# A change to a kernel

A Trainium2 kernel in raw Bass. Each change is traced through the code before it is run; then its result is given, and at the end why.

## The inputs

From the reference program:

~~~python
kernel_name = 'mk_decoder_preln_d2_seqx_r4_1bd807'
~~~

The reference program's inputs, by name, type and shape:

~~~text
x: float32 [8, 256, 256]
ctx_1024: float32 [8, 77, 256]
mask_1x1xSxS2_fk1: float32 [1, 1, 256, 77]
L0_attn_w_qkv: float32 [768, 256]
L0_attn_b_qkv: float32 [768]
L0_attn_qn_w: float32 [16]
L0_attn_kn_w: float32 [16]
L0_attn_w_proj: float32 [256, 256]
L0_attn_b_proj: float32 [256]
L0_xattn_Wq: float32 [256, 256]
L0_xattn_Wk: float32 [256, 256]
L0_xattn_Wv: float32 [256, 256]
L0_xattn_gq: float32 [16]
L0_xattn_bq: float32 [16]
L0_xattn_gk: float32 [16]
L0_xattn_bk: float32 [16]
L0_xattn_Wo: float32 [256, 256]
L0_xattn_bo: float32 [256]
L0_ffn_centroids: float32 [16, 256]
L0_ffn_expert_biases: float32 [16]
L0_ffn_Wr: float32 [16, 256, 256]
L0_ffn_br: float32 [16, 256]
L0_ffn_Ws: float32 [2, 256, 256]
L0_ffn_bs: float32 [2, 256]
L1_attn_Wq: float32 [256, 256]
L1_attn_bq: float32 [256]
L1_attn_Wk: float32 [256, 256]
L1_attn_bk: float32 [256]
L1_attn_Wv: float32 [256, 256]
L1_attn_bv: float32 [256]
L1_attn_Wo: float32 [256, 256]
L1_attn_bo: float32 [256]
L1_attn_head_mask: float32 [16]
L1_xattn_wq_w: float32 [256, 256]
L1_xattn_wq_b: float32 [256]
L1_xattn_wk_w: float32 [256, 256]
L1_xattn_wk_b: float32 [256]
L1_xattn_wv_w: float32 [256, 256]
L1_xattn_wv_b: float32 [256]
L1_xattn_dense_w: float32 [256, 256]
L1_xattn_dense_b: float32 [256]
L1_ffn_sim_matrix: float32 [256, 8]
L1_ffn_gates: float32 [8]
L1_ffn_q_proj: float32 [8, 256, 128]
L1_ffn_k_proj: float32 [8, 256, 128]
L1_ffn_v_proj: float32 [8, 256, 128]
L1_ffn_o_proj: float32 [8, 128, 256]
~~~

## The kernel

This version passes the check below. Parts that the changes do not touch are left out, as marked.

~~~python
import numpy as np
from contextlib import ExitStack, contextmanager
import concourse.bass as bass
from concourse import mybir
fp32 = mybir.dt.float32
bf16 = mybir.dt.bfloat16
ALU = mybir.AluOpType
ACT = mybir.ActivationFunctionType
AX = mybir.AxisListType
B, S, C = 8, 256, 256
SK = 77
H, DH = 16, 16
P = 128
T = B * S // P
PARTS = 6
LN_EPS = 1e-5
RMS_EPS = 1e-6
SCALE = DH ** -0.5
N_ROUTED = 16
N_ATTN = 8
TILES_OF = (slice(0, 1), slice(1, 3))
# ... lines 22 to 27 stand in the diff
        self.sem = sem
        self.per_batch = per_batch
        self.opening = opening
    def after(self, b, n):
        value = b * self.per_batch + n + self.opening
        assert isinstance(value, int) or value.min_val > 0
        return value
# ... lines 35 to 44 left out
def at(i, n=1):
    if isinstance(i, int):
        return slice(i, i + n)
    return bass.ds(i, n)
def self_attention(nc, shared, name, wqkv, bqkv, wo, qk_gain, at_end=None):
    x = shared.x
    with ExitStack() as ctx:
# ... lines 52 to 71 left out
        parts = [sb(f"parts_{n}", [P, 2 * H, PARTS, DH], bf16) for n in "qk"]
        stacks = [[sb(f"stack_{n}{u}", [P, H, S], bf16) for n in "qk"] for u in range(2)]
# ... lines 74 to 93 left out
        rstd_done = signal("rstd_done", 1)
# ... lines 95 to 99 left out
        qk_done = signal("qk_done", 2)
        v_done = signal("v_done", 1)
# ... lines 102 to 111 left out
        stack_in_psum = signal("stack_in_psum", 8)
        k_stack_done = signal("k_stack_done", 4)
        q_stack_done = signal("q_stack_done", 4)
# ... lines 115 to 119 left out
        max_t_done = signal("max_t_done", 1)
# ... lines 121 to 124 left out
        den_done = signal("den_done", 2)
        log_done = signal("log_done", 2)
        recip_done = signal("recip_done", 2)
        attn_done = signal("attn_done", 2)
        out_in_psum = signal("out_in_psum", 1)
        x_done = signal("x_done", 1, opening=1)
        ones_done = signal("ones_done", 4)
# ... lines 132 to 142 stand in the diff
                nc.gpsimd.tensor_scalar(var_eps[:, :], mean_var[:, :, 1], LN_EPS, None, ALU.add).then_inc(var_done.sem, 1)
                pool.wait_ge(var_done.sem, var_done.after(b, 1))
                nc.gpsimd.tensor_tensor(rstd[:, :], var_eps[:, :], shared.neg_half[:, 0:2], ALU.pow).then_inc(rstd_done.sem, 1)
            def split(b):
                for n in range(2):
                    pool.wait_ge(high_done.sem, high_done.after(b, n + 1))
                    high = parts[n][:, :, (0, 2)[n], :]
                    nc.gpsimd.tensor_tensor(rest[:, n], qk[:, n], high, ALU.subtract).then_inc(rest_done.sem, 1)
                for n in range(2):
                    pool.wait_ge(middle_done.sem, middle_done.after(b, n + 1))
# ... lines 153 to 162 stand in the diff
            split(B - 1)
            if at_end:
                at_end(pool)
        @block.sync
        def _(sp):
            def max_row(b, u):
                sp.wait_ge(max_t_done.sem, max_t_done.after(b, 1))
                for part in range(2):
                    row = PARTS * DH + part
                    sp.dma_start(stacks[u][0][row:row + 1], neg_max_t[part * H:(part + 1) * H, :]).then_inc(max_row_done.sem, 16)
# ... lines 173 to 175 left out
            sp.wait_ge(max_row_done.sem, max_row_done.after(B - 1, 32))
        @block.tensor
        def _(pe):
            def project(b):
                pe.wait_ge(xn_done.sem, xn_done.after(b, 2))
                for t in range(2):
                    for c in range(2):
# ... lines 183 to 188 stand in the diff
                                                wqkv[:, c, 0:2 * C], start=(c == 0), stop=(c == 1))
                    last.then_inc(qk_in_psum.sem, 1)
            def values(b):
                for t in range(2):
                    for c in range(2):
                        last = nc.tensor.matmul(v_bank[:, t, :], xn_t[:, c, t * P:(t + 1) * P],
                                                wqkv[:, c, 2 * C:3 * C], start=(c == 0), stop=(c == 1))
                last.then_inc(v_in_psum.sem, 1)
            def stack(b, u):
                for n in range(8):
# ... lines 199 to 202 left out
                    for h in range(4):
                        for t in range(2):
                            src = parts[which][:, t * H + 4 * (n % 4) + h].rearrange("p a d -> p (a d)")
                            last = nc.tensor.transpose(stack_bank(n)[0:PARTS * DH, h, t * P:(t + 1) * P], src, shared.ident_bf[:, :])
                    last.then_inc(stack_in_psum.sem, 1)
            def maxima(b, u, h):
                q, k = stacks[u]
                if h == 0:
                    pe.wait_ge(q_stack_done.sem, q_stack_done.after(b, 4))
                    pe.wait_ge(k_stack_done.sem, k_stack_done.after(b, 4))
                    pe.wait_ge(max_t_done.sem, max_t_done.after(b, 0))
                if h == 1:
                    pe.wait_ge(v_done.sem, v_done.after(b, 1))
                if h >= 2:
                    pe.wait_ge(max_done.sem, max_done.after(b, h - 1))
                for t in range(2):
                    last = nc.tensor.matmul(max_bank[h % 2][:, t, :], q[0:PARTS * DH, h, t * P:(t + 1) * P],
                                            k[0:PARTS * DH, h, :], start=True, stop=True)
                last.then_inc(max_in_psum.sem, 1)
            def max_transposed(b):
                pe.wait_ge(max_parts_done.sem, max_parts_done.after(b, 1))
                for t in range(2):
                    last = nc.tensor.transpose(neg_max_bank[0:2 * H, t * P:(t + 1) * P],
                                               neg_max_parts[:, t].rearrange("p a h -> p (a h)"), shared.ident_bf[:, :])
                last.then_inc(max_t_in_psum.sem, 1)
            def scores(b, u, p, left):
                q, k = stacks[u]
                if p == 0:
                    pe.wait_ge(max_row_done.sem, max_row_done.after(b, 32))
                    pe.wait_ge(q_stack_done.sem, q_stack_done.after(b, 4 * (1 + min(left, 1))))
                    pe.wait_ge(probs_done.sem, probs_done.after(b, 0))
                if p == 1:
                    pe.wait_ge(qk_done.sem, qk_done.after(b, 2 * (1 + min(left, 2))))
                if p >= 2:
                    pe.wait_ge(probs_done.sem, probs_done.after(b, p - 1))
                rows = PARTS * DH + 2
# ... lines 239 to 243 left out
            def weigh(b, u, g):
                if g % 2 == 0 and g == 0:
                    pe.wait_ge(v_done.sem, v_done.after(b, 1))
# ... lines 247 to 250 left out
                        last = nc.tensor.matmul(work_bank[g // 2][32 * j:32 * j + 32, g % 2, :], v[u][:, kt, h, :],
                                                probs[:, (h // 2) % 4, h % 2, kt, :], start=(kt == 0), stop=(kt == 1))
                last.then_inc(attn_in_psum.sem, 1)
            def output(b):
                pe.wait_ge(attn_done.sem, attn_done.after(b, 2))
                for t in range(2):
                    for g in range(4):
# ... lines 258 to 276 stand in the diff
                    pe.wait_ge(probs_done.sem, probs_done.after(b, H // 2))
                    values(b + 2)
# ... lines 279 to 308 stand in the diff
                act.wait_ge(xn_t_in_psum.sem, xn_t_in_psum.after(b, 1))
                nc.scalar.activation(xn_t[:, :, :], xn_bank[:, :, :], ACT.Copy).then_inc(xn_t_done.sem, 1)
            def square(b):
                act.wait_ge(qk_done.sem, qk_done.after(b, 2))
                nc.scalar.activation(qk_sq[:, :], qk[:, :], ACT.Square).then_inc(sq_done.sem, 1)
            def head_rms(b):
                act.wait_ge(ms_done.sem, ms_done.after(b, 1))
                nc.scalar.activation(head_ln[:, :], head_ms[:, :], ACT.Ln, bias=shared.rms_eps[:, :], scale=1.0 / DH).then_inc(ln_ms_done.sem, 1)
                act.wait_ge(ln_ms_done.sem, ln_ms_done.after(b, 1))
                nc.scalar.activation(head_rs[:, :], head_ln[:, :], ACT.Exp, scale=-0.5).then_inc(head_rs_done.sem, 1)
            def high(b):
                if qk_gain is not None:
                    act.wait_ge(qk_scaled.sem, qk_scaled.after(b, 1))
                    act.wait_ge(q_gained.sem, q_gained.after(b, 1))
                else:
                    act.wait_ge(qk_done.sem, qk_done.after(b, 2))
# ... lines 325 to 328 left out
            def stack_k(b, u):
                for n in range(4):
                    act.wait_ge(stack_in_psum.sem, stack_in_psum.after(b, n + 1))
                    nc.scalar.activation(stacks[u][1][0:PARTS * DH, 4 * n:4 * n + 4, :], stack_bank(n)[0:PARTS * DH], ACT.Copy)\
                        .then_inc(k_stack_done.sem, 1)
            def max_transposed(b):
                act.wait_ge(max_t_in_psum.sem, max_t_in_psum.after(b, 1))
                nc.scalar.activation(neg_max_t[:, :], neg_max_bank[0:2 * H, :], ACT.Copy).then_inc(max_t_done.sem, 1)
            def reciprocal(b, pair):
                act.wait_ge(den_done.sem, den_done.after(b, pair + 1))
# ... lines 339 to 351 stand in the diff
                for p in range(H // 2):
                    act.wait_ge(scores_in_psum.sem, scores_in_psum.after(b, p + 1))
                    if p >= 4:
                        act.wait_ge(attn_in_psum.sem, attn_in_psum.after(b, p // 2 - 1))
                    nc.scalar.activation(probs[:, p % 4], prob_bank[p % 2][:, :], ACT.Exp, scale=SCALE).then_inc(probs_done.sem, 1)
                    if left >= 2 and p == 1 and qk_gain is not None:
                        head_rms(b + 2)
                    if left >= 2 and p == 3:
                        high(b + 2)
                    if p == 6:
                        reciprocal(b, 0)
                reciprocal(b, 1)
                if left >= 2:
                    stack_k(b + 2, u)
                if left >= 1:
# ... lines 367 to 376 stand in the diff
            for b in range(B - 4, B):
                batch(b, b % 2, min(3, B - 1 - b))
        @block.vector
        def _(dve):
            def moments(b):
                for t in range(2):
                    nc.vector.bn_stats(stats[:, t], x[:, at(2 * b + t), :]).then_inc(stats_done.sem, 1)
                for t in range(2):
                    dve.wait_ge(stats_done.sem, stats_done.after(b, t + 1))
                    wait_apart(dve)
                    nc.vector.bn_aggr(mean_var[:, t], stats[:, t]).then_inc(moments_done.sem, 1)
            def normalise(b):
                dve.wait_ge(rstd_done.sem, rstd_done.after(b, 1))
                dve.wait_ge(moments_done.sem, moments_done.after(b, 2))
                dve.wait_ge(xn_t_in_psum.sem, xn_t_in_psum.after(b, 0))
                for t in range(2):
                    nc.vector.tensor_scalar(xn[:, t], x[:, at(2 * b + t), :], mean_var[:, t, 0:1], rstd[:, t:t + 1],
                                            ALU.subtract, ALU.mult).then_inc(xn_done.sem, 1)
            def projected(b):
                for t in range(2):
                    dve.wait_ge(qk_in_psum.sem, qk_in_psum.after(b, t + 1))
                    nc.vector.tensor_tensor(qk[:, :, t * H:(t + 1) * H, :],
                                            prob_bank[1][:, t].rearrange("p a (h d) -> p a h d", d=DH),
                                            bqkv[:, 0:2 * C].rearrange("p (a h d) -> p a h d", a=2, d=DH), ALU.add).then_inc(qk_done.sem, 1)
            def values(b, u):
                dve.wait_ge(v_in_psum.sem, v_in_psum.after(b, 1))
                bias = bqkv[:, 2 * C:3 * C].rearrange("p (h d) -> p h d", d=DH).unsqueeze(1).broadcast_to([P, 2, H, DH])
                nc.vector.tensor_tensor(v[u][:, :, :, 0:DH], v_bank[:, :, :].rearrange("p t (h d) -> p t h d", d=DH), bias, ALU.add)\
                    .then_inc(v_done.sem, 1)
            def head_ms_sum(b):
                dve.wait_ge(sq_done.sem, sq_done.after(b, 1))
                nc.vector.tensor_reduce(head_ms[:, :], qk_sq[:, :].rearrange("p a h d -> p (a h) d"), AX.X, ALU.add).then_inc(ms_done.sem, 1)
            def head_rms(b):
# ... lines 410 to 414 left out
                nc.vector.tensor_tensor(qk[:, 0], qk[:, 0], qk_gain[:, :].unsqueeze(1).broadcast_to([P, 2 * H, DH]), ALU.mult)\
                    .then_inc(q_gained.sem, 1)
            def middle(b):
                for n in range(2):
                    dve.wait_ge(rest_done.sem, rest_done.after(b, n + 1))
                    first, step = ((3, 2), (0, 5))[n]
                    nc.vector.tensor_copy(parts[n][:, :, first:6:step, :], rest[:, n].unsqueeze(2).broadcast_to([P, 2 * H, 2, DH]))\
                        .then_inc(middle_done.sem, 1)
            def stack_q(b, u):
                for n in range(4):
                    dve.wait_ge(stack_in_psum.sem, stack_in_psum.after(b, n + 5))
                    nc.vector.tensor_copy(stacks[u][0][0:PARTS * DH, 4 * n:4 * n + 4, :], stack_bank(4 + n)[0:PARTS * DH])\
                        .then_inc(q_stack_done.sem, 1)
# ... lines 428 to 438 left out
                wait_apart(dve)
                nc.vector.stream_shuffle(den[:, pair], work_bank[pair][:, :, :], [DH] * 32).then_inc(den_done.sem, 1)
            def divide(b, pair):
                dve.wait_ge(recip_done.sem, recip_done.after(b, pair + 1))
                nc.vector.tensor_tensor(attn[:, pair], work_bank[pair][:, :, :], den[:, pair], ALU.mult).then_inc(attn_done.sem, 1)
            def residual(b):
# ... lines 445 to 464 stand in the diff
                    if left >= 2 and qk_gain is not None:
                        if p == 0:
# ... lines 467 to 472 stand in the diff
                        middle(b + 2)
                    if p == 5:
# ... lines 475 to 480 stand in the diff
                if left >= 2:
                    values(b + 2, u)
# ... lines 483 to 504 stand in the diff
    with ExitStack() as ctx:
        def sb(n, shape, dt=fp32):
            return ctx.enter_context(nc.sbuf_tensor(f"{name}_{n}", shape, dt))
        def ps(n, shape, dt=fp32):
            return ctx.enter_context(nc.psum_tensor(f"{name}_{n}", shape, dt))
        signals = []
# ... lines 511 to 527 left out
        parts = [sb("parts_q", [P, 2 * H, PARTS, DH], bf16), sb("parts_k", [P, H, PARTS, DH], bf16)]
        q_stack = sb("q_stack", [PARTS * DH, H, S], bf16)
        k_stack = sb("k_stack", [PARTS * DH, H, SK], bf16)
# ... lines 531 to 548 left out
        rstd_done = signal("rstd_done", 1)
# ... lines 550 to 555 left out
        qk_done = signal("qk_done", 2)
        v_done = signal("v_done", 1)
# ... lines 558 to 589 left out
        qk_ready = qk_done if masked else normed
# ... lines 591 to 605 left out
        def _(pool):
# ... lines 607 to 611 left out
            def normalise(b):
                pool.wait_ge(moments_done.sem, moments_done.after(b, 2))
                wait_apart(pool)
                nc.gpsimd.tensor_scalar(var_eps[:, :], mean_var[:, :, 1], LN_EPS, None, ALU.add).then_inc(var_done.sem, 1)
                pool.wait_ge(var_done.sem, var_done.after(b, 1))
                nc.gpsimd.tensor_tensor(rstd[:, :], var_eps[:, :], shared.neg_half[:, 0:2], ALU.pow).then_inc(rstd_done.sem, 1)
# ... lines 618 to 634 left out
            def batch(b, u, left=4):
                if masked:
                    shift(b)
                if left >= 4:
                    normalise(b + 4)
                if left >= 2:
                    split(b + 2, u)
            normalise(0)
            normalise(1)
            split(0, 0)
            normalise(2)
            split(1, 1)
            normalise(3)
            with pool.Fori(0, (B - 4) // 2) as pair:
                for u in range(2):
                    batch(pair * 2 + u, u)
            for b in range(B - 4, B):
                batch(b, b % 2, B - 1 - b)
# ... lines 653 to 655 left out
        def _(pe):
            def keys(b, u, values_before):
                pe.wait_ge(loaded[u].sem, 8 * (b - u) + 16)
                pe.wait_ge(v_done.sem, v_done.after(values_before, 0))
                pe.wait_ge(qk_done.sem, qk_done.after(b, 0))
# ... lines 661 to 663 left out
            def values(b, u, keys_before):
                pe.wait_ge(qk_done.sem, qk_done.after(keys_before, 2))
                for c in range(2):
                    last = nc.tensor.matmul(kv_bank[0:SK, C:2 * C], ctx_t[u][:, c, :], wkv[:, c, C:2 * C], start=(c == 0), stop=(c == 1))
                last.then_inc(v_in_psum.sem, 1)
            def transpose_xn(b):
                pe.wait_ge(xn_done.sem, xn_done.after(b, 2))
                pe.wait_ge(qk_done.sem, qk_done.after(b, 0))
# ... lines 672 to 681 left out
            def stack(b):
                pe.wait_ge(low_done.sem, low_done.after(b, 2))
                out = ring[0][:, :, :].bitcast(bf16)
                for h in range(H):
                    last = nc.tensor.transpose(out[0:PARTS * DH, h // 8, SK_PAD * (h % 8):SK_PAD * (h % 8) + SK],
                                               parts[1][0:SK, h].rearrange("p a d -> p (a d)"), shared.ident_bf[0:SK, 0:SK])
                last.then_inc(k_stack_in_psum.sem, 1)
                for half in range(2):
# ... lines 690 to 692 left out
                    for h in range(8):
                        for t in range(2):
                            last = nc.tensor.transpose(out[0:PARTS * DH, h // 4, S * (h % 4) + t * P:S * (h % 4) + (t + 1) * P],
# ... lines 696 to 732 left out
            def weigh(b, u, g):
                if g == 0:
                    pe.wait_ge(x_done.sem, x_done.after(b, 0))
                    pe.wait_ge(v_done.sem, v_done.after(b, 1))
# ... lines 737 to 741 left out
            def output(b):
                pe.wait_ge(attn_done.sem, attn_done.after(b, 2))
                for t in range(2):
                    for g in range(4):
                        last = nc.tensor.matmul(work_bank[0][:, t, :], attn[:, g // 2, g % 2, t * P:(t + 1) * P], wo[:, g, :],
                                                start=(g == 0), stop=(g == 3))
                last.then_inc(out_in_psum.sem, 1)
            def batch(b, u, left=4):
# ... lines 750 to 773 left out
                if left >= 1:
                    pe.wait_ge(probs_done.sem, probs_done.after(b, 4))
                    stack(b + 1)
                if left >= 2:
                    values(b + 2, u, b + 2 + min(left - 2, 1))
                output(b)
# ... lines 780 to 782 left out
            for b in range(3):
# ... lines 784 to 786 left out
                if b < 2:
                    values(b, b, b)
                if b == 1:
                    stack(0)
            with pe.Fori(0, (B - 4) // 2) as pair:
                for u in range(2):
                    batch(pair * 2 + u, u)
            for b in range(B - 4, B):
                batch(b, b % 2, B - 1 - b)
        @block.scalar
        def _(act):
            def xn_transposed(b):
                act.wait_ge(xn_t_in_psum.sem, xn_t_in_psum.after(b, 1))
                nc.scalar.activation(xn_t[:, :, :], q_bank[:, :, :], ACT.Copy).then_inc(xn_t_done.sem, 1)
            def projected(b, u):
                act.wait_ge(q_in_psum.sem, q_in_psum.after(b, 1))
                if not (isinstance(b, int) and b < 2):
                    act.wait_ge(rest_done.sem, rest_done.after(b - 1, 0))
                nc.scalar.activation(qk[u][:, 0:2 * H, :], q_bank[:, :, :].rearrange("p t (h d) -> p (t h) d", d=DH), ACT.Copy)\
                    .then_inc(qk_done.sem, 1)
                act.wait_ge(k_in_psum.sem, k_in_psum.after(b, 1))
                nc.scalar.activation(qk[u][0:SK, 2 * H:3 * H, :], kv_bank[0:SK, 0:C].rearrange("p (h d) -> p h d", d=DH), ACT.Copy)\
                    .then_inc(qk_done.sem, 1)
            def square(b, u):
                act.wait_ge(centred.sem, centred.after(b, 1))
                nc.scalar.activation(qk_sq[:, :, :], qk[u][:, :, :], ACT.Square).then_inc(sq_done.sem, 1)
# ... lines 813 to 820 left out
            def high(b, u):
                act.wait_ge(qk_ready.sem, qk_ready.after(b, n_qk_ready))
                for n in range(2):
                    first = (0, 2)[n]
                    heads = (2 * H, H)[n]
                    nc.scalar.activation(parts[n][:, :, first:first + 3, :], qk[u][:, HEADS_OF[n]].unsqueeze(2).broadcast_to([P, heads, 3, DH]),
                                         ACT.Copy).then_inc(high_done.sem, 1)
            def stack_k(b):
                act.wait_ge(k_stack_in_psum.sem, k_stack_in_psum.after(b, 1))
                src = ring[0][:, :, :].bitcast(bf16)[0:PARTS * DH].rearrange("p a (h s) -> p (a h) s", s=SK_PAD)
                nc.scalar.activation(k_stack[:, :, :], src[:, :, 0:SK], ACT.Copy).then_inc(k_stack_done.sem, 1)
            def stack_q(b):
                act.wait_ge(q_stack_in_psum.sem, q_stack_in_psum.after(b, 2))
                nc.scalar.activation(q_stack[:, 8:16, :], ring[0][:, :, :].bitcast(bf16)[0:PARTS * DH].rearrange("p a (h s) -> p (a h) s", s=S),
                                     ACT.Copy).then_inc(q_high_stack_done.sem, 1)
# ... lines 836 to 858 left out
            def batch(b, u, left=4):
                if masked:
                    if left >= 3:
                        xn_transposed(b + 3)
# ... lines 863 to 868 left out
                else:
# ... lines 870 to 872 left out
                    if left >= 3:
                        xn_transposed(b + 3)
                    sigmoids(b, (2, 3))
                    if left >= 3:
                        projected(b + 3, 1 - u)
                    copy_attn(b)
                    if left >= 3:
                        square(b + 3, 1 - u)
                if left >= 1:
                    stack_k(b + 1)
                    stack_q(b + 1)
                if left >= 2:
                    high(b + 2, u)
            act.wait_ge(zeros_done.sem, 4)
            for b in range(2):
                xn_transposed(b)
                if not masked:
                    projected(b, b)
                    square(b, b)
                    head_rs_of(b)
                if b == 0:
                    high(0, 0)
            stack_k(0)
            stack_q(0)
            high(1, 1)
            xn_transposed(2)
            if not masked:
                projected(2, 0)
                square(2, 0)
            with act.Fori(0, (B - 4) // 2) as pair:
                for u in range(2):
                    batch(pair * 2 + u, u)
            for b in range(B - 4, B):
                batch(b, b % 2, B - 1 - b)
        @block.vector
        def _(dve):
            def moments(b):
                for t in range(2):
                    nc.vector.bn_stats(stats[:, t], x[:, at(2 * b + t), :]).then_inc(stats_done.sem, 1)
                for t in range(2):
                    dve.wait_ge(stats_done.sem, stats_done.after(b, t + 1))
                    wait_apart(dve)
                    nc.vector.bn_aggr(mean_var[:, t], stats[:, t]).then_inc(moments_done.sem, 1)
            def normalise(b):
                dve.wait_ge(rstd_done.sem, rstd_done.after(b, 1))
                dve.wait_ge(moments_done.sem, moments_done.after(b, 2))
                dve.wait_ge(xn_t_in_psum.sem, xn_t_in_psum.after(b, 0))
                for t in range(2):
                    nc.vector.tensor_scalar(xn[:, t], x[:, at(2 * b + t), :], mean_var[:, t, 0:1], rstd[:, t:t + 1],
                                            ALU.subtract, ALU.mult).then_inc(xn_done.sem, 1)
            def values(b, u):
                dve.wait_ge(v_in_psum.sem, v_in_psum.after(b, 1))
                v_src = kv_bank[0:SK, C:2 * C].rearrange("p (h d) -> p h d", d=DH)
                if masked:
                    nc.vector.tensor_tensor(v[u][:, :, 0:DH], v_src, bqkv[0:SK, 2 * C:3 * C].rearrange("p (h d) -> p h d", d=DH), ALU.add)\
                        .then_inc(v_done.sem, 1)
                else:
                    nc.vector.tensor_copy(v[u][:, :, 0:DH], v_src).then_inc(v_done.sem, 1)
            def projected(b, u):
                dve.wait_ge(k_in_psum.sem, k_in_psum.after(b, 1))
                if not (isinstance(b, int) and b < 2):
                    dve.wait_ge(rest_done.sem, rest_done.after(b - 1, 0))
                nc.vector.tensor_tensor(qk[u][0:SK, 2 * H:3 * H, :], kv_bank[0:SK, 0:C].rearrange("p (h d) -> p h d", d=DH),
                                        bqkv[0:SK, C:2 * C].rearrange("p (h d) -> p h d", d=DH), ALU.add).then_inc(qk_done.sem, 1)
                dve.wait_ge(q_in_psum.sem, q_in_psum.after(b, 1))
                nc.vector.tensor_tensor(qk[u][:, 0:2 * H, :].rearrange("p (t h) d -> p t (h d)", t=2), q_bank[:, :, :],
                                        bqkv[:, 0:C].unsqueeze(1).broadcast_to([P, 2, C]), ALU.add).then_inc(qk_done.sem, 1)
            def centre(b, u):
                dve.wait_ge(qk_done.sem, qk_done.after(b, 2))
# ... lines 942 to 956 left out
            def middle(b):
# ... lines 958 to 963 left out
            def stack_q(b):
                dve.wait_ge(q_stack_in_psum.sem, q_stack_in_psum.after(b, 1))
                nc.vector.tensor_copy(q_stack[:, 0:8, :], ring[1][:, :, :].bitcast(bf16)[0:PARTS * DH].rearrange("p a (h s) -> p (a h) s", s=S))\
                    .then_inc(q_low_stack_done.sem, 1)
# ... lines 968 to 983 left out
            def residual(b):
                dve.wait_ge(out_in_psum.sem, out_in_psum.after(b, 1))
                xb = x[:, at(2 * b, 2), :]
                nc.vector.tensor_tensor(xb, work_bank[0][:, :, :], xb, ALU.add).then_inc(x_done.sem, 1)
            def batch(b, u, left=4):
                if masked:
                    for n in range(4):
                        mask_scores(b, n)
                    if left >= 4:
                        moments(b + 4)
                    if left >= 3:
                        projected(b + 3, 1 - u)
                    if left >= 4:
                        normalise(b + 4)
# ... lines 998 to 1001 left out
                else:
                    if left >= 2:
                        head_norm(b + 2, u)
                    if left >= 4:
                        moments(b + 4)
                    if left >= 3:
                        centre(b + 3, 1 - u)
                    if left >= 4:
                        normalise(b + 4)
                    if left >= 3:
                        sum_squares(b + 3)
                if left >= 1:
                    stack_q(b + 1)
                if left >= 2:
                    values(b + 2, u)
                residual(b)
                if left >= 2:
                    middle(b + 2)
            def front(b):
                if masked:
                    projected(b, b % 2)
                if b < 2:
                    values(b, b % 2)
                moments(b + 1)
                normalise(b + 1)
# ... lines 1027 to 1032 left out
            moments(0)
            normalise(0)
            front(0)
            middle(0)
            front(1)
            stack_q(0)
            middle(1)
            front(2)
            with dve.Fori(0, (B - 4) // 2) as pair:
                for u in range(2):
                    batch(pair * 2 + u, u)
            for b in range(B - 4, B):
                batch(b, b % 2, B - 1 - b)
def shared_and_routed_experts(nc, shared, name, centroids, bias, wr, ws, wb):
    x = shared.x
    with ExitStack() as ctx:
# ... lines 1049 to 1084 left out
        rstd_done = signal("rstd_done", 1)
# ... lines 1086 to 1107 left out
        def _(pool):
# ... lines 1109 to 1118 left out
            def normalise(b):
                pool.wait_ge(moments_done.sem, moments_done.after(b, 2))
                wait_apart(pool)
                nc.gpsimd.tensor_scalar(var_eps[:, :], mean_var[:, :, 1], LN_EPS, None, ALU.add).then_inc(var_done.sem, 1)
                pool.wait_ge(var_done.sem, var_done.after(b, 1))
                nc.gpsimd.tensor_tensor(rstd[:, :], var_eps[:, :], shared.neg_half[:, 0:2], ALU.pow).then_inc(rstd_done.sem, 1)
            with pool.Fori(0, B) as b:
                normalise(b)
        @block.tensor
        def _(pe):
# ... lines 1129 to 1163 left out
            def batch(b, u, left=1):
# ... lines 1165 to 1176 left out
            with pe.Fori(0, (B - 2) // 2) as pair:
                for u in range(2):
                    batch(pair * 2 + u, u)
            batch(B - 2, 0)
            batch(B - 1, 1, 0)
        @block.scalar
        def _(act):
            def front(b, u):
# ... lines 1185 to 1192 left out
            with act.Fori(0, B // 2) as pair:
                for u in range(2):
                    front(pair * 2 + u, u)
        @block.vector
        def _(dve):
            def moments(b):
# ... lines 1199 to 1204 left out
            def normalise(b, u):
                dve.wait_ge(rstd_done.sem, rstd_done.after(b, 1))
                dve.wait_ge(moments_done.sem, moments_done.after(b, 2))
                for t in range(2):
                    nc.vector.tensor_scalar(un[u][:, t], x[:, at(2 * b + t), :], mean_var[:, t, 0:1], rstd[:, t:t + 1],
                                            ALU.subtract, ALU.mult).then_inc(u_done.sem, 1)
# ... lines 1211 to 1249 left out
            def residual(b):
                dve.wait_ge(acc_done.sem, acc_done.after(b + 1, 0))
                xb = x[:, at(2 * b, 2), :]
                nc.vector.tensor_tensor(xb, xb, acc[:, :, :], ALU.add).then_inc(x_done.sem, 1)
            def batch(b, u, left=1):
                if left:
                    moments(b + 1)
                start_acc(b, u)
                if left:
                    normalise(b + 1, 1 - u)
# ... lines 1260 to 1265 left out
                residual(b)
            dve.wait_ge(constants_done.sem, 8)
            moments(0)
            normalise(0, 0)
            route(0)
            gate(0, 0)
            with dve.Fori(0, (B - 2) // 2) as pair:
                for u in range(2):
                    batch(pair * 2 + u, u)
            batch(B - 2, 0)
            batch(B - 1, 1, 0)
def attention_of_experts(nc, shared, name, sim, gate, wq, wk, wv, wo, causal):
    x = shared.x
    with ExitStack() as ctx:
# ... lines 1280 to 1350 left out
        rstd_done = signal("rstd_done", 1)
# ... lines 1352 to 1385 left out
        v_done = signal("v_done", 1)
# ... lines 1387 to 1400 left out
        def _(pool):
# ... lines 1402 to 1414 left out
            def normalise(b):
                pool.wait_ge(moments_done.sem, moments_done.after(b, 2))
                wait_apart(pool)
                nc.gpsimd.tensor_scalar(var_eps[:, :], mean_var[:, :, 1], LN_EPS, None, ALU.add).then_inc(var_done.sem, 1)
                pool.wait_ge(var_done.sem, var_done.after(b, 1))
                nc.gpsimd.tensor_tensor(rstd[:, :], var_eps[:, :], shared.neg_half[:, 0:2], ALU.pow).then_inc(rstd_done.sem, 1)
# ... lines 1421 to 1426 left out
            normalise(0)
            unit_columns()
            token_norms(0)
            normalise(1)
            token_norms(1)
            with pool.Fori(2, B) as b:
                normalise(b)
                token_norms(b)
        @block.tensor
        def _(pe):
# ... lines 1437 to 1473 left out
            def project_v(b, u):
                pe.wait_ge(v_done.sem, v_done.after(b, 0))
# ... lines 1476 to 1493 left out
            def weigh(b):
                pe.wait_ge(probs_t_done.sem, probs_t_done.after(b, 1))
                pe.wait_ge(v_done.sem, v_done.after(b, 1))
# ... lines 1497 to 1499 left out
            def output(b, n):
# ... lines 1501 to 1509 left out
            def front(b):
                transpose_u(b)
                route(b)
                transpose_experts(b)
                for n in range(N_ATTN // 2):
                    spread(b, n)
            def batch(b, u, left=2):
# ... lines 1517 to 1531 left out
                for n in range(N_ATTN):
                    output(b, n)
# ... lines 1534 to 1543 left out
            front(0)
# ... lines 1545 to 1547 left out
            front(1)
            with pe.Fori(0, (B - 2) // 2) as pair:
                for u in range(2):
                    batch(pair * 2 + u, u)
            batch(B - 2, 0, 1)
            batch(B - 1, 1, 0)
        @block.scalar
        def _(act):
            def square(b):
                for t in range(2):
                    act.wait_ge(u_done.sem, u_done.after(b, t + 1))
                    nc.scalar.activation(un_sq[:, t, :], un[:, t, :], ACT.Square, accum_out=norm_sq[:, t:t + 1]).then_inc(sq_done.sem, 1)
# ... lines 1560 to 1582 left out
            def copy_v(b):
                act.wait_ge(v_in_psum.sem, v_in_psum.after(b, 1))
                nc.scalar.activation(v[:, :, :], qkv_bank[2][:, :].rearrange("p (t c) -> p t c", t=2), ACT.Copy).then_inc(v_done.sem, 1)
# ... lines 1586 to 1591 left out
            def front(b):
                square(b)
                copy_u_t(b)
                copy_experts_t(b)
                route_softmax_exps(b)
            def batch(b, left=2):
                exponentials(b)
                if left >= 2:
                    square(b + 2)
# ... lines 1601 to 1615 left out
            front(0)
# ... lines 1617 to 1619 left out
            front(1)
            with act.Fori(0, B - 2) as b:
                batch(b)
            batch(B - 2, 1)
            batch(B - 1, 0)
        @block.vector
        def _(dve):
            def moments(b):
# ... lines 1628 to 1634 left out
            def normalise(b):
                dve.wait_ge(rstd_done.sem, rstd_done.after(b, 1))
# ... lines 1637 to 1680 left out
            def mask_inputs(b, u, n):
                dve.wait_ge(mask_in_psum.sem, mask_in_psum.after(b, n + 1))
                if n == 0 and not (isinstance(b, int) and b < 2):
# ... lines 1684 to 1721 left out
            def front(b, u):
                moments(b)
                normalise(b)
# ... lines 1725 to 1728 left out
            def batch(b, u, left=2):
                score_maxima(b)
                if left >= 2:
                    normalise(b + 2)
# ... lines 1733 to 1741 left out
                if left >= 3:
                    moments(b + 3)
            dve.wait_ge(constants_done.sem, 4)
            moments(0)
# ... lines 1746 to 1752 left out
            normalise(0)
# ... lines 1754 to 1757 left out
            front(1, 1)
            moments(2)
            with dve.Fori(0, (B - 4) // 2) as pair:
                for u in range(2):
                    batch(pair * 2 + u, u, 3)
            for b in range(B - 4, B):
                batch(b, b % 2, min(3, B - 1 - b))
LEAST = float(np.finfo(np.float32).min)
def decoder(nc, w, out, first=1, last=6):
    with ExitStack() as ctx:
# ... lines 1768 to 1798 left out
        qk_gain = sb("a0_qk_gain", [P, DH])
# ... lines 1800 to 1849 left out
        with nc.Block() as block:
# ... lines 1851 to 1855 left out
            def _(pool):
# ... lines 1857 to 1872 left out
                nc.gpsimd.tensor_tensor(qk_gain[:, :], gain[:, 0], gain[:, 1], ALU.mult).then_inc(prepared, 1)
# ... lines 1874 to 1889 left out
        if first <= 1 <= last:
            self_attention(nc, shared, "a0", qk_gain=qk_gain, at_end=prepare_routed, **a0)
# ... lines 1892 to 1911 left out
        if first <= 4 <= last:
            self_attention(nc, shared, "a1", qk_gain=None, **a1)
# ... lines 1914 to 1929 left out
def laid_out(inputs):
# ... lines 1931 to 1933 left out
    def per_head(w, bias):
        o = np.zeros((4, 2 * DH, 4, w.shape[0]), w.dtype)
        o[:, 0:DH] = w.T.reshape(4, 4, DH, w.shape[0]).transpose(1, 2, 0, 3)
        if bias is not None:
# ... lines 1938 to 1941 left out
    a = {
# ... lines 1943 to 1946 left out
        "a0_gain": np.stack([f["L0_attn_qn_w"], f["L0_attn_kn_w"]]),
# ... lines 1948 to 1964 left out
        "x0_gain": np.stack([f["L0_xattn_gq"], f["L0_xattn_gq"], f["L0_xattn_gk"]]),
        "x0_offset": np.stack([f["L0_xattn_bq"], f["L0_xattn_bq"], f["L0_xattn_bk"]]),
# ... lines 1967 to 1985 left out
~~~

## The check

Each version is built for the chip and then run in the instruction-level simulator with its race detector on. The run must end, and the outputs must be finite and agree with the reference within bounds. A version can fail by a data race, a semaphore race, a deadlock, NaN or inf, wrong values, a read of memory that it has not written, or a refusal by the build. The simulator fills memory that was never written with NaN and refuses most reads of bytes that still belong to an earlier tile. The race detector takes semaphore waits and drains, with what follows from them, as order. Queue order serves between TensorE's matmuls and transposes, except in the row-tile case below; on another engine it does not order a compute instruction's write after an earlier compute instruction's read, whatever the distance. It also counts as data races, when nothing orders them, two engines on one PSUM bank and 32-partition quadrant, reads included; two matmuls from different row tiles of one tiling mode into one bank and quadrant; and two Pool instructions in which different Q7 cores both read or both write the same 16 partitions, the cores being counted from each operand's start partition. A wait on an engine's compute instruction covers its earlier compute instructions. Most reads of SBUF or PSUM bytes last written under another tensor's name are refused, padding included.

## Change 1, to the kernel above

~~~diff
--- before.py
+++ after.py
@@ -22,6 +22,8 @@
 NORM_EPS = 1e-12
 SK_PAD = 128
 HEADS_OF = (slice(0, 2 * H), slice(2 * H, 3 * H))
+FIRST_STEPS, LATER_STEPS = range(2), range(2, H // 2)
+SPLIT_STEP = 9
 LN_EXP_TABLES = "natural_log_exp_and_others"
 class Signal:
     def __init__(self, sem, per_batch, opening=0):
@@ -132,11 +134,6 @@
         block = layer_block(ctx, nc, signals)
         @block.gpsimd
         def _(pool):
-            for u in range(2):
-                nc.gpsimd.memset(stacks[u][1][PARTS * DH:P], 1.0).then_inc(ones_done.sem, 1)
-                pool.wait_ge(ones_done.sem, 2 * u + 1)
-                nc.gpsimd.memset(v[u][:, :, :, DH:2 * DH], 1.0).then_inc(ones_done.sem, 1)
-                pool.wait_ge(ones_done.sem, 2 * u + 2)
             def normalise(b):
                 pool.wait_ge(moments_done.sem, moments_done.after(b, 2))
                 wait_apart(pool)
@@ -153,10 +150,16 @@
                     nc.gpsimd.tensor_tensor(parts[n][:, :, (4, 1)[n], :], rest[:, n], parts[n][:, :, (3, 0)[n], :],
                                             ALU.subtract).then_inc(low_done.sem, 1)
             normalise(0)
+            normalise(1)
+            pool.wait_ge(rstd_done.sem, rstd_done.after(1, 1))
+            for u in range(2):
+                nc.gpsimd.memset(stacks[u][1][PARTS * DH:P], 1.0).then_inc(ones_done.sem, 1)
+                pool.wait_ge(ones_done.sem, 2 * u + 1)
+                nc.gpsimd.memset(v[u][:, :, :, DH:2 * DH], 1.0).then_inc(ones_done.sem, 1)
+                pool.wait_ge(ones_done.sem, 2 * u + 2)
             split(0)
-            normalise(1)
+            normalise(2)
             split(1)
-            normalise(2)
             with pool.Fori(0, B - 3) as b:
                 normalise(b + 3)
                 split(b + 2)
@@ -183,6 +186,8 @@
                         last = nc.tensor.transpose(xn_bank[:, c, t * P:(t + 1) * P], xn[:, t, c * P:(c + 1) * P], shared.ident[:, :])
                 last.then_inc(xn_t_in_psum.sem, 1)
                 pe.wait_ge(xn_t_done.sem, xn_t_done.after(b, 1))
+                if isinstance(b, int) and b == 1:
+                    pe.wait_ge(qk_done.sem, qk_done.after(b, 0))
                 for t in range(2):
                     for c in range(2):
                         last = nc.tensor.matmul(prob_bank[1][:, t].rearrange("p a s -> p (a s)"), xn_t[:, c, t * P:(t + 1) * P],
@@ -258,19 +263,21 @@
                         last = nc.tensor.matmul(work_bank[0][:, t, :], attn[:, g // 2, g % 2, t * P:(t + 1) * P], wo[:, g, :],
                                                 start=(g == 0), stop=(g == 3))
                 last.then_inc(out_in_psum.sem, 1)
-            def main(b, u, left):
-                for p in range(H // 2):
+            def main(b, u, steps, left=3):
+                for p in steps:
                     scores(b, u, p, left)
                     if left >= 1:
                         maxima(b + 1, 1 - u, 2 * p)
                         maxima(b + 1, 1 - u, 2 * p + 1)
+                    if p == 0 and not (isinstance(b, int) and b == 0):
+                        output(b - 1)
                     if p == 2:
                         pe.wait_ge(x_done.sem, x_done.after(b, 0))
                     if p % 2 == 0 and p >= 2:
                         weigh(b, u, p // 2 - 1)
+            def batch(b, u, left=3):
+                main(b, u, LATER_STEPS, left)
                 weigh(b, u, 3)
-            def batch(b, u, left=3):
-                main(b, u, left)
                 if left >= 1:
                     pe.wait_ge(max_done.sem, max_done.after(b + 1, H))
                 if left >= 2:
@@ -279,30 +286,39 @@
                     stack(b + 2, u)
                 if left >= 1:
                     max_transposed(b + 1)
-                output(b)
                 if left >= 3:
                     pe.wait_ge(max_t_done.sem, max_t_done.after(b + 1, 1))
                     pe.wait_ge(q_stack_done.sem, q_stack_done.after(b + 2, 2))
                     project(b + 3)
+                if left >= 1:
+                    main(b + 1, 1 - u, FIRST_STEPS, min(3, B - 2 - b) if isinstance(b, int) else 3)
             for opened in (probs_done, x_done):
                 pe.sem_inc(opened.sem, 1)
-            pe.wait_ge(ones_done.sem, 4)
-            for b in range(2):
-                project(b)
-                values(b)
-                stack(b, b)
-                pe.wait_ge(v_done.sem, v_done.after(b, 1))
-                pe.wait_ge(q_stack_done.sem, q_stack_done.after(b, 4))
-            project(2)
+            project(0)
+            values(0)
+            project(1)
+            pe.wait_ge(qk_done.sem, qk_done.after(1, 2))
+            stack(0, 0)
+            pe.wait_ge(v_done.sem, v_done.after(0, 1))
+            values(1)
+            pe.wait_ge(v_done.sem, v_done.after(1, 1))
             for h in range(H):
                 maxima(0, 0, h)
+                if h == SPLIT_STEP:
+                    stack(1, 1)
             pe.wait_ge(max_done.sem, max_done.after(0, H))
             max_transposed(0)
+            pe.wait_ge(max_t_done.sem, max_t_done.after(0, 1))
+            pe.wait_ge(q_stack_done.sem, q_stack_done.after(1, 2))
+            project(2)
+            pe.wait_ge(ones_done.sem, 4)
+            main(0, 0, FIRST_STEPS)
             with pe.Fori(0, (B - 4) // 2) as pair:
                 for u in range(2):
                     batch(pair * 2 + u, u)
             for b in range(B - 4, B):
                 batch(b, b % 2, min(3, B - 1 - b))
+            output(B - 1)
         @block.scalar
         def _(act):
             def xn_transposed(b):
@@ -339,13 +355,6 @@
                 nc.scalar.activation(log_den[:, pair], den[:, pair], ACT.Ln).then_inc(log_done.sem, 1)
                 act.wait_ge(log_done.sem, log_done.after(b, pair + 1))
                 nc.scalar.activation(den[:, pair], log_den[:, pair], ACT.Exp, scale=-1.0).then_inc(recip_done.sem, 1)
-            def front(b, u):
-                xn_transposed(b)
-                if qk_gain is not None:
-                    square(b)
-                    head_rms(b)
-                high(b)
-                stack_k(b, u)
             def batch(b, u, left=3):
                 if left >= 2 and qk_gain is not None:
                     square(b + 2)
@@ -367,10 +376,22 @@
                     max_transposed(b + 1)
                 if left >= 3:
                     xn_transposed(b + 3)
-            front(0, 0)
-            front(1, 1)
+            xn_transposed(0)
+            if qk_gain is not None:
+                square(0)
+            xn_transposed(1)
+            if qk_gain is not None:
+                head_rms(0)
+            high(0)
+            if qk_gain is not None:
+                square(1)
+            stack_k(0, 0)
+            if qk_gain is not None:
+                head_rms(1)
+            high(1)
+            stack_k(1, 1)
+            max_transposed(0)
             xn_transposed(2)
-            max_transposed(0)
             with act.Fori(0, (B - 4) // 2) as pair:
                 for u in range(2):
                     batch(pair * 2 + u, u)
@@ -445,20 +466,10 @@
                 dve.wait_ge(out_in_psum.sem, out_in_psum.after(b, 1))
                 xb = x[:, at(2 * b, 2), :]
                 nc.vector.tensor_tensor(xb, work_bank[0][:, :, :], xb, ALU.add).then_inc(x_done.sem, 1)
-            def front(b, u):
-                moments(b)
-                normalise(b)
-                projected(b)
-                values(b, u)
-                if qk_gain is not None:
-                    head_ms_sum(b)
-                    head_rms(b)
-                middle(b)
-                stack_q(b, u)
-            def batch(b, u, left=3):
-                if left >= 3:
-                    moments(b + 3)
-                for p in range(H // 2):
+            def main(b, u, steps, left=3):
+                for p in steps:
+                    if p == 0 and left >= 3:
+                        moments(b + 3)
                     if left >= 1:
                         maximum(b + 1, 2 * p)
                         maximum(b + 1, 2 * p + 1)
@@ -467,6 +478,8 @@
                             head_ms_sum(b + 2)
                         if p == 2:
                             head_rms(b + 2)
+                    if p == 0 and not (isinstance(b, int) and b == 0):
+                        residual(b - 1)
                     if left >= 3 and p == 1:
                         normalise(b + 3)
                     if left >= 2 and p == 6:
@@ -475,6 +488,8 @@
                         denominator(b, 0)
                     if p == 7:
                         divide(b, 0)
+            def batch(b, u, left=3):
+                main(b, u, LATER_STEPS, left)
                 if left >= 1:
                     max_parts(b + 1)
                 denominator(b, 1)
@@ -483,22 +498,44 @@
                 divide(b, 1)
                 if left >= 2:
                     stack_q(b + 2, u)
-                residual(b)
                 if left >= 3:
                     projected(b + 3)
-            front(0, 0)
-            front(1, 1)
+                if left >= 1:
+                    main(b + 1, 1 - u, FIRST_STEPS, min(3, B - 2 - b) if isinstance(b, int) else 3)
+            moments(0)
+            normalise(0)
+            moments(1)
+            normalise(1)
+            projected(0)
+            values(0, 0)
+            if qk_gain is not None:
+                head_ms_sum(0)
+                head_rms(0)
+            middle(0)
+            projected(1)
+            if qk_gain is not None:
+                head_ms_sum(1)
+            stack_q(0, 0)
             moments(2)
+            values(1, 1)
+            if qk_gain is not None:
+                head_rms(1)
             normalise(2)
-            projected(2)
             for h in range(H):
                 maximum(0, h)
+                if h == SPLIT_STEP - 3:
+                    middle(1)
+                if h == SPLIT_STEP:
+                    stack_q(1, 1)
             max_parts(0)
+            projected(2)
+            main(0, 0, FIRST_STEPS)
             with dve.Fori(0, (B - 4) // 2) as pair:
                 for u in range(2):
                     batch(pair * 2 + u, u)
             for b in range(B - 4, B):
                 batch(b, b % 2, min(3, B - 1 - b))
+            residual(B - 1)
 def cross_attention(nc, shared, name, ctx_dram, wq, wkv, wo, bqkv=None, mask=None, gain=None, offset=None, at_end=None):
     x = shared.x
     masked = mask is not None
~~~

### Trace

1. Hunks in order.
- Constants `FIRST_STEPS` = 0..1, `LATER_STEPS` = 2..7, `SPLIT_STEP` = 9.
- Pool: the four ones memsets move behind `normalise(0)`, `normalise(1)` and a wait on `rstd_done`; the normalise/split order shifts.
- PE `project`: a new wait on `qk_done.after(b, 0)` for b == 1, before the matmuls into `prob_bank[1]`.
- PE: `main` takes steps; `output(b - 1)` moves into step 0 of the next batch; the prologue is rewritten; `ones_done` wait moves.
- ACT: `front` is unrolled and interleaved.
- DVE: `main`/`batch` are split, `residual(b - 1)` moves to step 0, the prologue is rewritten, `residual(B - 1)` closes.

2. Pool order. New: normalise 0, normalise 1, ones, split 0, normalise 2, split 1, then the loop normalise(b+3), split(b+2). `normalise(1)` overwrites `var_eps` and `rstd`. It waits `moments_done.after(1, 2)`. `rstd` of batch 0 is read by DVE `normalise(0)`; DVE runs `moments(0)`, `normalise(0)`, `moments(1)`. Its `bn_aggr` of batch 1 is issued after a `stats_done` wait for batch 1, and a wait on an engine's compute instruction covers its earlier compute instructions, so `moments_done` at 4 implies `normalise(0)` finished reading. `mean_var` is rewritten by `moments(1)` on DVE after `normalise(0)` read it: the `stats_done` wait for the later `bn_stats` covers the earlier reads. Closed.

3. Does the ones placement deadlock? Pool waits for `rstd_done.after(1, 1)` = 2 (plus the opening 0), its own increment. Then `ones_done` 1..4. PE waits `ones_done` 4 just before `main(0, 0, FIRST_STEPS)`. Readers of the ones: `stacks[u][1]` rows 96 and 97 in `scores`, and `v[u]` halves in `weigh`; both come after that wait on PE. The first k read in `maxima` uses rows 0:96 only. DVE writes `v[u][..., 0:DH]` in `values`, disjoint bytes from the memset's DH:2*DH. No overlap.

4. The Pool memset pairs have their own waits between them, so Q7 sharing is ordered; `memset(stacks[u][1][96:128])` uses different start partitions from the neighbours. The neighbour before is `rstd` pow, now waited for by the new `rstd_done` wait; the neighbour after is `split(0)`, after `ones_done` 4. Closed by those waits. `normalise(1)` after `normalise(0)`: all on 128 partitions from partition 0, same core per partition.

5. PE prologue semaphores against DVE. PE: `project(0)` needs xn of 0, ACT's `xn_transposed(0)`. DVE `normalise(0)` runs first. PE then does `values(0)`, writing `v_bank`, then `project(1)`: `xn_done.after(1, 2)` from DVE `normalise(1)`, which waits `xn_t_in_psum.after(1, 0)` = 1: `project(0)`'s transposes. Good. `xn_bank` is overwritten by the transposes of batch 1: ACT's copy of batch 0 is covered by `xn_t_done.after(0, 1)` inside `project(0)`. ACT's copy `xn_transposed(1)` overwrites `xn_t`, read by `project(0)` and `values(0)` matmuls: `xn_t_in_psum` 2 is on a later PE transpose, covering them. Closed.

6. `prob_bank[1]` in `project(1)`: the new wait `qk_done.after(1, 0)` = 2 means DVE `projected(0)` finished both reads. DVE's `projected(0)` needs `qk_in_psum` 1, 2 from `project(0)`. DVE reaches it after `normalise(1)`, which needs nothing from `project(1)`. No cycle.

7. `qk` has one buffer. DVE `projected(1)` overwrites `qk` of batch 0. Readers of batch 0 on other engines: ACT `square(0)`, `high(0)`, Pool `split` subtract. DVE order: `middle(0)` then `projected(1)`. `middle(0)` waits `rest_done.after(0, 2)`, Pool's second subtract, which reads `qk` and follows `high_done` 2. So both Pool reads and ACT's high reads are ordered before. `square(0)` precedes high on ACT. `head_rms(0)` on DVE writes `qk`; ordered on its own engine behind the reduced waits as before. Closed by `rest_done.after(b, n + 1)`.

8. `qk_sq`, `head_ms`, `head_ln`, `head_rs` for batch 1. ACT `square(1)` sits after `high(0)`, which waits `qk_scaled.after(0, 1)`, a DVE instruction after `head_ms_sum(0)`; the `qk_sq` read is done. DVE `head_ms_sum(1)` overwrites `head_ms`, read by ACT `head_rms(0)`; `sq_done.after(1, 1)` is a later ACT instruction. ACT `head_rms(1)` overwrites `head_rs`: DVE `head_rms(0)` is before `head_ms_sum(1)`, whose `ms_done` ACT awaits. Closed.

9. With `qk_gain is None` ("a1"): ACT runs transposes 0 and 1, then `high(0)` on `qk_done` 2, `stack_k(0, 0)`, `high(1)` on `qk_done` 4. `high(1)` overwrites `parts`, read by PE `stack(0, 0)`. ACT `stack_k(0, 0)` waits `stack_in_psum` 1..4, the `which` for k; q transposes (n = 4..7) read `parts[0]`. Does `high(1)` write `parts[0]` before q transposes of batch 0 end? Lines 325 to 328 are left out; in the old code `high(1)` followed `stack_k(0)` directly too, though `projected(1)` then followed `stack_q(0)`. Here `projected(1)` precedes `stack_q(0)` on DVE.

10. Question: what now orders ACT's `high(1)` write of `parts[0]` after PE's transposes n = 4..7 of `stack(0, 0)`? In the None case, the printed waits are `qk_done.after(1, 2)` = 4, reached before `stack(0, 0)` even starts (PE waits for it), and `stack_in_psum.after(0, 4)` = 4. Before, `projected(1)` came behind `stack_q(0)`'s wait of `stack_in_psum` 8 on DVE, so `qk_done` carried it. In the loop, `high(b + 2)` comes at p == 3 after `stack(b + 1)` was long done and its `scores_in_psum` wait covers it. So the order would have to come from lines 325 to 328, four lines.

11. Size of those lines: `high` needs a loop header `for n in range(2)`, a target and an activation with `high_done` over two lines. That is about four lines without a wait, by comparison with the cross attention `high`, where header, `first`, `heads` and a two-line activation make five. A wait there cannot be seen.
With gain ("a0"), `high(1)` waits `qk_scaled.after(1, 1)` and `q_gained.after(1, 1)`. DVE's `head_rms(1)` comes after `stack_q(0, 0)`, whose waits run to `stack_in_psum.after(0, 8)`. So layer a0 is closed, and layer a1 has no printed wait on stack steps 5..8.

12. Could another a1 path close it? `stack_k` increments only follow n = 1..4. ACT between `stack_k(0, 0)` and `high(1)` has nothing when `qk_gain` is None. `qk_done` 4 is from `projected(1)`, issued after `middle(0)` and before `stack_q(0, 0)`. Nothing covers n = 5..8. The order of n within stack: `stack_k` uses `stack_bank(n)` for n 0..3, `stack_q` uses 4..7, so the q transposes are last. The parts written by `high(1)` with n = 0 are q's `parts[0]`, exactly what steps 4..7 read. A write against an unordered PE read is a data race.

13. Middle and low writes: `middle(1)` sits at h == 6 after `stack_q(0)`, fine. Pool `split(1)` low writes follow `middle_done`. `rest` overwritten by Pool `split(1)`: `high_done.after(1, 1)`; DVE `middle(0)` reads are covered by `middle_done` in `split(0)`.

14. Steady loop. `output(b)` now falls in batch b+1 step 0, writing `work_bank[0]` after `attn_done.after(b, 2)`; `weigh(b + 1, u, 0)` at p == 2 waits `x_done.after(b + 1, 0)`, and DVE `residual(b)` is at step 0, before `maximum` at p = 1. DVE at step 0 of b+1 awaits maxima 0 and 1, issued on PE before `output`. `moments(b + 3)` reads rows of x for other batches. No cycle. The prologue's `maxima(0, h)` need `max_done` h - 1; `stack(1, 1)` at h = 9 needs `middle(1)` at DVE h = 6, then low; DVE `stack_q(1, 1)` follows maximum 9, which PE issued. Fine, and `project(2)` waits `q_stack_done.after(1, 2)`.

15. Weighing. Deadlocks and unwritten reads close. The prologue's a1 layer leaves ACT's `high(1)` write of `parts[0]` unordered with `stack(0, 0)`'s q transposes, unless the omitted lines hold a wait; the previous order came through `stack_q` before `projected(1)`. The forecast is a data race on `parts_q` in the second self attention, with a pass the alternative.

Verdict before the run: it fails with a data race (chance of passing: 40 in 100).

### Result

The version failed with a data race.

~~~text
RaceCondition: Single-core race (core 0)
WRITE(a1_parts_q) without proper synchronization with prior op READ(a1_parts_q) which is PE instruction #2693, but this WRITE is only synchronized with PE instructions through #2692.
Prior Instruction I-5965 :  PE Matmult wait:S[a1_k_stack_done]>=1 out=[dt.bfloat16@a1_prob_bank1_set:[[2048, 96], [1, 128]]] in=[dt.bfloat16@ident_bf_set:[[128, 128], [1, 128]], dt.bfloat16@a1_parts_q_set:[[3072, 128], [1, 96]]] start_tensor_calc=True stop_tensor_calc=True is_transpose=True tile_size=(128, 128) tile_position=(0, 0) 
Current Instruction I-7515 : ACT Activation wait:S[a1_qk_done]>=4 out=[dt.bfloat16@a1_parts_q_set:[[3072, 128], [96, 32], [1, 48]]] in=[dt.float32@a1_qk_set:[[1024, 128], [16, 32], [0, 3], [1, 16]], 0, 1, 0] func=ActivationFunctionType.Copy  update:S[a1_high_done]++1
~~~

## Trying a fix

Steps 10 and 12 found this. I-7515 is a1's `high(1)`, waiting `a1_qk_done` >= 4; `stack_k(0, 0)` carries it through PE #2692, the last k transpose. #2693 opens the q transposes of `stack(0, 0)`. ACT needs `stack_in_psum` at 8 before `high(1)`.

~~~diff
--- before.py
+++ after.py
@@ -389,4 +389,5 @@
             if qk_gain is not None:
                 head_rms(1)
+            act.wait_ge(stack_in_psum.sem, stack_in_psum.after(0, 8))
             high(1)
             stack_k(1, 1)
~~~

At count 8 all transposes of `stack(0, 0)` have read `parts`, so both writes of `high(1)` are ordered. No cycle arises: those transposes need `stack_k(0, 0)`, already issued, and likely at most `stack_q(0, 0)`, neither of which needs `high(1)`. In a0, `q_gained` already implies the count. The remaining risk is a second race hidden by this one, in bank reuse behind left-out lines; a0 ran the same prologue first, which makes that less likely. Chance of passing: 85 in 100.

The patched version passed the check.

The run confirms that the wait closes the reported race and that nothing else fails the check, bank reuse behind left-out lines included; the patched version was not run on a chip. "a0 ran the same prologue first" is loose ground: a0 adds its gain calls. The patch cures the fault. It gives up the overlap of a1's `high(1)` with the q transposes, of which the part that writes `parts[0]` was the race; only the write of `parts[1]`, behind the k transposes already, could have kept it. ACT could instead await `q_stack_done.after(0, 4)`, which is more order.

## Why change 1 failed

The check sets the rule: a write needs a wait that covers earlier reads on another engine. Before the change PE ran `project(1)` after `stack(0, 0)` and a wait on `q_stack_done`, so `xn_transposed(1)` on ACT and `projected(1)` on DVE came behind the q transposes. The change puts `project(1)` ahead of `stack(0, 0)`, and in a1 nothing that ACT awaits before `high(1)` then covers those transposes. The Trainium skill's page "Trainium Architecture — The Big Picture" calls unsynchronised concurrent access to the same memory a real hazard, so a chip could transpose batch 1's q for batch 0 (not run).

The trace in hindsight. The forecast was right. Steps 10 and 12 decided it.

Step 9 is false in "the old code `high(1)` followed `stack_k(0)` directly too": the old ACT `front(1, 1)` began with `xn_transposed(1)`. Its wait on `xn_t_in_psum` 2 came from a PE transpose issued after `stack(0, 0)`, a second protection that step 10 leaves out.

Steps 10 and 11 rested on left-out lines of `high`; the message, with synchronisation only through #2692, settles that no wait there covers the q transposes. Step 8 also rested partly on left-out lines, those that increment `qk_scaled`. Step 12's "n = 1..4" and "n = 5..8" hold only as counts of `stack_in_psum`; in the n of `stack` they are 0..3 and 4..7.

To carry over. When a change moves work ahead of other work on an engine, list which waits ordered each buffer's overwrite after its readers on other engines, those that follow from other waits included, and check that they still do, separately for each variant that skips conditional calls.
